# A change to a kernel

A Trainium2 kernel in Tile for eight cores. Each change is traced through the code before it is run; then its result is given, and at the end why.

## The inputs

From the reference program:

~~~python
kernel_name = 'mk_adj_resnorm_d2_adj_64_ac3c1c'
~~~

The reference program's inputs, by name, type and shape, before any split over the cores:

~~~text
x: bfloat16 [4096, 64]
adj: bfloat16 [4096, 4096]
L0_gnn_W1: bfloat16 [64, 64]
L0_gnn_wih1: bfloat16 [192, 64]
L0_gnn_whh1: bfloat16 [192, 64]
L0_gnn_bih1: bfloat16 [192]
L0_gnn_bhh1: bfloat16 [192]
L0_gnn_W2: bfloat16 [64, 64]
L0_gnn_wih2: bfloat16 [192, 64]
L0_gnn_whh2: bfloat16 [192, 64]
L0_gnn_bih2: bfloat16 [192]
L0_gnn_bhh2: bfloat16 [192]
L1_gnn_weight: bfloat16 [64, 64]
L1_gnn_bias: bfloat16 [64]
~~~

## The kernel

This version passes the check below.

~~~python
from concourse import mybir
import concourse.bass as bass
BF = mybir.dt.bfloat16
F32 = mybir.dt.float32
I16 = mybir.dt.int16
ALU = mybir.AluOpType
ACTF = mybir.ActivationFunctionType
GROUP = [list(range(8))]
W_SHIFT = float(2 ** 27)
EPS = 1e-5
def input_shard_spec():
    return {"adj": (("core_a", "core_b", "hbm"), None)}
def kernel(tc, ins, outs):
    nc = tc.nc
    ET = mybir.EngineType
    adj, x, out = ins["adj"], ins["x"], outs[0]
    with tc.sbuf_pool(name="cst", bufs=1) as cst, \
         tc.sbuf_pool(name="big", bufs=1) as big, \
         tc.sbuf_pool(name="wrk", bufs=2) as wrk, \
         tc.psum_pool(name="psw", bufs=3) as psw, \
         tc.psum_pool(name="psg", bufs=2) as psg, \
         tc.psum_pool(name="psr", bufs=3) as psr, \
         tc.manual_schedule(engines={ET.PE, ET.DVE, ET.Activation, ET.Pool, ET.SP}):
        halves = [slice(0, 64), slice(64, 128)]
        qs = [slice(0, 128), slice(128, 256)]
        adjT = [big.tile([128, 4, 512], BF, name=f"adjT{g}") for g in range(8)]
        wT = [big.tile([128, 4, 512], I16, name=f"wT{g}") for g in range(8)]
        xall = big.tile([128, 32, 64], BF, name="xall")
        ident8 = cst.tile([128, 128], BF, name="ident8")
        obc = cst.tile([128, 64], BF, name="obc")
        osum = cst.tile([1, 1], F32, name="osum")
        pace = cst.tile([128, 1], BF, name="pace")
        xown = cst.tile([128, 4, 64], BF, name="xown")
        ident = cst.tile([128, 128], BF, name="ident")
        mw = cst.tile([128, 128], BF, name="mw")
        nw = cst.tile([128, 512], BF, name="nw")
        mhalf = cst.tile([128, 2], F32, name="mhalf")
        ones1 = cst.tile([128, 128], BF, name="ones1")
        epst = cst.tile([128, 1], F32, name="epst")
        nident = cst.tile([128, 128], BF, name="nident")
        cmat = cst.tile([128, 64], BF, name="cmat")
        bias_n = cst.tile([128, 2, 64], BF, name="bias_n")
        bcol = cst.tile([128, 2, 2, 3], F32, name="bcol")
        brz = cst.tile([128, 2, 2], F32, name="brz")
        wg = cst.tile([128, 64], BF, name="wg")
        obias = cst.tile([1, 64], BF, name="obias")
        wl = cst.tile([128, 2, 64], BF, name="wl")
        wgc = cst.tile([128, 64], BF, name="wgc")
        wih_n = cst.tile([128, 2, 4, 64], BF, name="wih_n")
        whh_n = cst.tile([128, 2, 4, 64], BF, name="whh_n")
        wtb = cst.tile([128, 2, 3, 64], BF, name="wtb")
        fih = cst.tile([128, 2, 3, 128], BF, name="fih")
        whh = cst.tile([128, 2, 3, 128], BF, name="whh")
        ry = cst.tile([128, 2, 128], BF, name="ry")
        xT = cst.tile([128, 256], BF, name="xT")
        nxT = cst.tile([128, 256], BF, name="nxT")
        nh1T = cst.tile([128, 256], BF, name="nh1T")
        hall = [big.tile([128, 8, 2, 64], BF, name=f"hall{q}") for q in range(2)]
        sall = [big.tile([128, 8, 2, 64], BF, name=f"sall{q}") for q in range(2)]
        gat = [big.tile([32, 8, 4, 64], BF, name=f"gat{b}") for b in range(4)]
        def load_x(g):
            nc.gpsimd.dma_start(out=xall[:, 4 * g:4 * g + 4, :], in_=x[512 * g:512 * g + 512, :].rearrange("(c p) f -> p c f", p=128))
        def g0(name, l):
            return ins[f"L0_gnn_{name}{l + 1}"]
        def load_bias(e, j, name):
            e.dma_start(out=bias_n[3 * j:3 * j + 3, 0, :], in_=ins["L0_gnn_" + name][:].rearrange("(k g) -> k g", k=3))
        def load_adj(e, g):
            e.dma_start_transpose(out=adjT[g][:], in_=adj[:, 512 * g:512 * (g + 1)])
        def load_w(e, t, name, l):
            e.dma_start(out=t[0:48, l, :, :], in_=g0(name, l)[:, :].rearrange("(p c) d -> p c d", c=4))
        def w_gnn(e, l):
            load_w(e, wih_n, "wih", l)
            load_w(e, whh_n, "whh", l)
        nc.scalar.preload_act_table(ACTF.Sigmoid)
        for c in (2, 0):
            nc.sync.dma_start_transpose(out=adjT[7][:, c:c + 2, :], in_=adj[:, 3584 + 128 * c:3840 + 128 * c])
        nc.vector.memset(nw[:], -128.0)
        nc.vector.memset(mw[:], -128.0)
        nc.vector.memset(ident[:], 0.0)
        for t in (wih_n, whh_n, bias_n):
            nc.vector.memset(t[:], 0.0)
        for t in (wl, wg, cmat, wgc):
            nc.vector.memset(t[64:128], 0.0)
        w_gnn(nc.scalar, 0)
        load_adj(nc.sync, 6)
        load_adj(nc.sync, 5)
        for g in (4, 3, 2, 1):
            load_adj(nc.sync, g)
        for q in range(2):
            nc.sync.dma_start_transpose(out=adjT[0][:, :, 256 * q:256 * q + 256], in_=adj[256 * q:256 * q + 256, 0:512])
        load_x(7)
        load_x(6)
        nc.vector.memset(ones1[:], 1.0)
        nc.vector.memset(mhalf[:], -0.5)
        nc.vector.memset(epst[:], EPS)
        for t in (fih, whh, ry, obc, wtb):
            nc.vector.memset(t[:], 0.0)
        nc.gpsimd.affine_select(out=mw[:], in_=mw[:], compare_op=ALU.is_gt, fill=0.0, base=0,
                                pattern=[[-1, 128]], channel_multiplier=1)
        nc.gpsimd.affine_select(out=mw[:], in_=mw[:], compare_op=ALU.not_equal, fill=12800.0, base=0,
                                pattern=[[-1, 128]], channel_multiplier=1)
        nc.gpsimd.affine_select(out=ident[:], in_=ident[:], compare_op=ALU.not_equal, fill=1.0, base=0,
                                pattern=[[-1, 128]], channel_multiplier=1)
        for l in range(2):
            nc.gpsimd.dma_start(out=wl[0:64, l, :], in_=g0("W", l)[:, :])
        load_x(5)
        load_w(nc.gpsimd, wih_n, "wih", 1)
        load_w(nc.gpsimd, whh_n, "whh", 1)
        nc.gpsimd.dma_start(out=wg[0:64, :], in_=ins["L1_gnn_weight"][:, :])
        nc.gpsimd.dma_start(out=obias[:], in_=ins["L1_gnn_bias"][:].rearrange("(o g) -> o g", o=1))
        pid = nc.gpsimd.partition_id()
        load_x(4)
        load_x(3)
        load_x(2)
        for j, name in enumerate(("bih1", "bhh1", "bih2", "bhh2")):
            load_bias(nc.gpsimd, j, name)
        def load_late(g):
            if g == 4:
                nc.gpsimd.tensor_copy(pace[:], adjT[4][:, 0, 0:1])
                load_x(1)
                load_x(0)
                nc.gpsimd.tensor_copy(xown[:], xall[:, bass.ds(pid * 4, 4), :])
            if g == 4:
                for s in halves:
                    nc.gpsimd.tensor_copy(ry[s, 1, s], cmat[0:64, :])
        def mm(out, lhs, rhs, **kw):
            for s in halves:
                nc.tensor.matmul(out[s], lhs[:, s], rhs, **kw)
        def prep_weights():
            g_ps = psr.tile([64, 64], F32, name="g_ps", tag="r")
            nc.tensor.matmul(g_ps[:], wg[:], cmat[:], start=True, stop=True)
            nc.scalar.copy(wgc[0:64, :], g_ps[:])
            wt_ps = psr.tile([128, 256], F32, name="wt_ps", tag="r")
            h_ps = psr.tile([128, 4, 48], F32, name="h_ps", tag="r")
            mm(wt_ps[:, 0:64], wl[:].rearrange("p l d -> p (l d)"), ident[:, 0:64], start=True, stop=True)
            gv = wt_ps[:, 64:256].rearrange("p (c m) -> p c m", c=4)
            for dst, src in ((gv, wih_n), (h_ps, whh_n)):
                for c in range(4):
                    for l in range(2):
                        nc.tensor.matmul(dst[halves[l], c, :], src[:, l, c, :], ident[:, 0:48], start=True, stop=True)
            wtw = wrk.tile([128, 64], BF, name="wtw")
            nc.scalar.copy(wtw[:], wt_ps[:, 0:64])
            for l in range(2):
                nc.scalar.copy(wtb[halves[l], l, :, :].rearrange("p k (m c) -> p c k m", c=4), gv[halves[l]].rearrange("p c (k m) -> p c k m", k=3))
            yield
            f_ps = psr.tile([128, 2, 3, 64], F32, name="f_ps", tag="r")
            for s in halves:
                nc.tensor.matmul(f_ps[s, :, :, :], wtw[:], wtb[:], start=True, stop=True)
            c_ps = psr.tile([128, 64], F32, name="c_ps", tag="r")
            for s in halves:
                nc.tensor.matmul(c_ps[s, :], wgc[:], cmat[:], start=True, stop=True)
            for s in halves:
                nc.scalar.copy(fih[s, :, :, s], f_ps[s, :, :, :])
            hw = wrk.tile([128, 3, 64], BF, name="hw")
            nc.scalar.activation(hw[:].rearrange("p k (m c) -> p c k m", c=4), h_ps[:].rearrange("p c (k m) -> p c k m", k=3), ACTF.Copy, scale=-1.0)
            for s in halves:
                nc.scalar.activation(ry[s, 0, s], c_ps[s, :], ACTF.Copy, scale=8.0 * W_SHIFT)
            yield
            for l in range(2):
                for s in halves:
                    nc.gpsimd.tensor_copy(whh[s, l, :, s], hw[halves[l], :, :])
            yield
            yield
            nc.vector.tensor_copy(bias_n[:, 1, :], bias_n[:, 0, :])
            b_ps = psr.tile([128, 12], F32, name="b_ps", tag="r")
            mm(b_ps, bias_n[:].rearrange("k a b -> k (a b)"), ident[:, 0:12], start=True, stop=True)
            nc.vector.tensor_copy(bcol[:].rearrange("p l t k -> p (l t k)"), b_ps[:])
            nc.vector.tensor_tensor(brz[:], bcol[:, :, 0, 0:2], bcol[:, :, 1, 0:2], op=ALU.add)
            yield
        def prep_x():
            x_ps = psr.tile([128, 2, 128], BF, name="x_ps", tag="r")
            for b in range(4):
                nc.tensor.transpose(x_ps[halves[b % 2], b // 2, :], xown[:, b, :], ident[:])
            nc.scalar.activation(nxT[:], x_ps[:].rearrange("p q i -> p (q i)"), ACTF.Copy, scale=-1.0)
            nc.gpsimd.tensor_scalar(xT[:], nxT[:], -1.0, None, op0=ALU.mult)
            yield
        mask, runs = {}, {31: None}
        def w_mask(g, cs=slice(0, 4)):
            if cs.stop == 4:
                mask[g] = wrk.tile([128, 4, 512], BF, name="mask", bufs=5)
            nc.vector.tensor_scalar(mask[g][:, cs, :], adjT[g][:, cs, :], 0.0, None, op0=ALU.not_equal)
        def w_runs(hi, lo):
            for c in range(hi, lo - 1, -1):
                m = mask[c // 4][:, c % 4, :]
                if c == 31:
                    runs[30] = m
                elif c > 0:
                    r = wrk.tile([128, 512], BF, name="run", bufs=18)
                    for q in range(2):
                        nc.vector.tensor_tensor(r[:, 256 * q:256 * q + 256], runs[c][:, 256 * q:256 * q + 256], m[:, 256 * q:256 * q + 256], op=ALU.add)
                    runs[c - 1] = r[:]
        w_todo = list(range(31, -1, -1))
        w_open = []
        def w_pass(last, pool=None, tag="w"):
            if not last:
                c = w_todo.pop(0)
                w_open.append((c, (pool or psw).tile([128, 512], F32, name="pw", tag=tag)))
            c, pw = w_open[-1]
            if not last or runs[c] is not None:
                lhs, rhs = (nw, runs[c]) if last else (mw, mask[c // 4][:, c % 4, :])
                mm(pw, lhs, rhs, start=not last, stop=(last or runs[c] is None))
        def w_mm(n, *args, **kw):
            for _ in range(n):
                w_pass(False, *args, **kw)
                w_pass(True, *args, **kw)
        def w_ev(engines):
            for e in engines:
                c, pw = w_open.pop(0)
                dst = wT[c // 4][:, c % 4, :]
                if e == "A":
                    nc.scalar.activation(dst, pw[:], ACTF.Relu)
                else:
                    nc.vector.tensor_scalar(dst, pw[:], 0.0, None, op0=ALU.max)
        def fill(n):
            for _ in range(n):
                w_mm(1)
                w_ev("A")
        def new_sums(l):
            gp[l] = [psg.tile([128, 4, 128], F32, name="gp", tag="g") for q in range(2)]
            return [t[:, 3, :] for t in gp[l]]
        def step(mp, lhs, c, q, first=False, last=False):
            for h in range(2):
                o = 256 * q + 128 * h
                nc.tensor.matmul(mp[q][halves[h]], lhs, adjT[c // 4][:, c % 4, o:o + 128], start=first, stop=last, skip_group_check=True)
        hn, gp = [None, None], [None, None]
        def gates_u(l, uT):
            hn[l] = cst.tile([128, 256], BF, name=f"hn{l}")
            if l == 1:
                new_sums(1)
            for q in range(2):
                hn_ps = psr.tile([128, 128], F32, name="hn_ps", tag="r")
                mm(hn_ps, whh[:, l, 2, :], uT[:, qs[q]], start=True, stop=True)
                nc.scalar.activation(hn[l][:, qs[q]], hn_ps[:], ACTF.Identity, bias=bcol[:, l, 1, 2:3])
                for k in range(2):
                    mm(gp[l][q][:, k, :], whh[:, l, k, :], uT[:, qs[q]], start=(l == 1 and k == 0), stop=False, skip_group_check=True)
                yield
        class Gru:
            def __init__(self, l, mp, nuT):
                self.l, self.mp, self.nuT, self.st = l, mp, nuT, [{}, {}]
            def tile(self, q, name):
                self.st[q][name] = t = wrk.tile([128, 128], BF, name=f"{name}{q}")
                return t[:]
            def a(self, q, copy=nc.vector.tensor_copy):
                copy(self.tile(q, "a"), self.mp[q])
            def gates(self, q):
                for k in range(2):
                    self.gate(q, k)
            def gate(self, q, k):
                mm(gp[self.l][q][:, k, :], fih[:, self.l, k, :], self.st[q]["a"][:], start=False, stop=(k < 2), skip_group_check=True)
            def act(self, q, k):
                nc.scalar.activation(self.tile(q, "rzn"[k]), gp[self.l][q][:, k, :], ACTF.Sigmoid if k < 2 else ACTF.Tanh,
                                     bias=brz[:, self.l, k:k + 1] if k < 2 else bcol[:, self.l, 0, 2:3])
            def th_mult(self, q):
                nc.vector.tensor_tensor(self.tile(q, "th"), self.st[q]["r"][:], hn[self.l][:, qs[q]], op=ALU.mult)
            def th(self, q):
                self.gate(q, 2)
                mm(gp[self.l][q][:, 2, :], ident, self.st[q]["th"][:], start=False, stop=True, skip_group_check=True)
            def zpart(self, q, then=lambda: None):
                nza, z = self.tile(q, "nza"), self.st[q]["z"][:]
                nc.vector.tensor_scalar(self.tile(q, "zb"), z, -1.0, 1.0, op0=ALU.mult, op1=ALU.add)
                then()
                nc.vector.tensor_tensor(nza, z, self.nuT[:, qs[q]], op=ALU.mult)
                if self.l == 1:
                    nc.vector.tensor_tensor(self.tile(q, "xz"), xT[:, qs[q]], nza, op=ALU.subtract)
            def npart(self, q, between=lambda: None, dve=lambda: None, before=lambda: None):
                v = self.tile(q, "v")
                nc.vector.tensor_tensor(v, self.st[q]["n"][:], self.st[q]["zb"][:], op=ALU.mult)
                dve()
                if self.l == 1:
                    nc.vector.tensor_tensor(v, v, self.st[q]["nza"][:], op=ALU.max)
                rows = psr.tile([128, 128] if self.l == 0 else [128, 2, 2, 65], F32, name="rows", tag="r")
                dst = rows[:]
                if self.l == 1:
                    dst = rows[:, :, :, 0:64]
                    nc.vector.memset(rows[:, 1, :, 64:65], (64 * EPS) ** 0.5)
                first, mat0, mat1 = ("nza", nident[:], ident[:]) if self.l == 0 else ("xz", ryf, ryf)
                before()
                mm(dst, self.st[q][first], mat0, start=True, stop=False)
                between()
                mm(dst, v, mat1, start=False, stop=True)
                return rows
        ryf = ry[:].rearrange("p a b -> p (a b)")
        mp1 = new_sums(0)
        warm = psr.tile([128, 512], F32, name="warm", tag="r")
        for _ in range(6):
            nc.tensor.matmul(warm[:], nw[:, 0:128], nw[:], start=True, stop=True)
        stages = []
        w_load = {7: 4, 6: 4, 5: 3, 4: 2, 3: 2, 2: 2, 1: 0, 0: 0}
        def stage(n=1):
            for _ in range(n):
                while stages and next(stages[0], "end") == "end":
                    stages.pop(0)
        def first_product(g, cs=range(3, -1, -1)):
            for c in [4 * g + k for k in cs]:
                for q in range(2):
                    step(mp1, xall[:, c, :], c, q, first=(c == 31))
            if cs[-1] == 0:
                load_late(g)
        late = {5: prep_weights()}
        for g, columns in ((7, 4), (6, 4), (5, 4), (4, 4), (3, 2), (2, 2), (1, 1)):
            if g == 7:
                w_mask(7, slice(2, 4))
                w_runs(31, 30)
                w_mm(1)
                w_ev("A")
                columns -= 1
                first_product(7, (3, 2))
                w_mask(7, slice(0, 2))
                first_product(7, (1, 0))
                nc.vector.tensor_scalar(ident8[:], ident[:], 8.0, None, op0=ALU.mult)
                nc.vector.tensor_scalar(nident[:], ident[:], -1.0, None, op0=ALU.mult)
                nc.vector.tensor_scalar(cmat[0:64, :], ident[0:64, 0:64], -1.0 / 64, None, op0=ALU.add)
                w_runs(29, 28)
            else:
                if g == 6:
                    w_mask(6, slice(2, 4))
                    w_mask(6, slice(0, 2))
                else:
                    w_mask(g)
                first_product(g)
            if g in late:
                stages.append(late[g])
                stage()
            if g == 1:
                stages += [gates_u(0, nxT)]
                stage(2)
                break
            if 1 < g < 7:
                w_runs(4 * g + 3, 4 * g)
            for i in range(columns):
                fill(1)
                if i == (1 if g == 5 else 0):
                    stage()
                if (g, i) == (2, 0):
                    stages.append(prep_x())
                    stage(2)
        g1 = Gru(0, mp1, nxT)
        def last_product(q):
            for c in range(3, -1, -1):
                step(mp1, xall[:, c, :], c, q, last=(c == 0))
        last_product(0)
        g1.a(0)
        w_mm(1)
        w_ev("D")
        g1.gates(0)
        g1.act(0, 0)
        g1.act(0, 1)
        last_product(1)
        g1.a(1)
        g1.th_mult(0)
        w_mm(1)
        w_ev("A")
        w_mm(1)
        g1.gates(1)
        g1.zpart(0)
        w_runs(7, 6)
        fin = [wrk.tile([128, 64], BF, name=f"fin{b}") for b in range(4)]
        with tc.collective(replica_groups=GROUP, shared_outs=[t[:] for t in (*hall, *sall, *gat)], sems=8) as cc:
            def send(dst, src, i, pat, sizes=None):
                inc = cc.remote_dma_broadcast_einops(dst[:], src[:], remote_sem=cc.sems[i], repeat=pat, sizes=sizes)
                cc.wait_inc(cc.sems[i], inc, acquire=[dst[:]])
            def send1(q):
                snd = wrk.tile([128, 2, 64], BF, name=f"send1{q}")
                nc.scalar.activation(snd[:].rearrange("p h f -> p (h f)"), rows[:], ACTF.Relu)
                send(hall[q], snd, q, "R p h f -> S p R h f")
            def h1(q):
                nc.vector.tensor_tensor(nh1T[:, qs[q]], g1.st[q]["nza"][:], g1.st[q]["v"][:], op=ALU.subtract)
                nc.vector.tensor_scalar(nh1T[:, qs[q]], nh1T[:, qs[q]], 0.0, None, op0=ALU.min)
            g1.th(0)
            g1.act(0, 2)
            g1.act(1, 0)
            g1.act(1, 1)
            w_mm(1, psr, "r")
            rows = g1.npart(0, lambda: w_pass(False))
            send1(0)
            g1.th_mult(1)
            g1.zpart(1)
            g1.th(1)
            w_ev("D")
            g1.act(1, 2)
            w_pass(True)
            w_ev("A")
            w_pass(False)
            rows = g1.npart(1, between=lambda: w_pass(True))
            send1(1)
            w_ev("A")
            w_mm(1)
            h1(0)
            h1(1)
            stages += [gates_u(1, nh1T)]
            stage(2)
            w_ev("AA")
            w_runs(5, 4)
            nc.vector.tensor_reduce(osum[:], obias[:], axis=mybir.AxisListType.X, op=ALU.add)
            nc.vector.tensor_scalar(osum[:], osum[:], 1.0 / 64, None, op0=ALU.mult)
            nc.vector.tensor_scalar(obc[0:1, :], obias[:], osum[:], None, op0=ALU.subtract)
            w_mask(0)
            w_runs(3, 1)
            mp2 = [t[:, 3, :] for t in gp[1]]
            g2 = Gru(1, mp2, nh1T)
            def l2(q, t, at=None, then=None):
                for r in range(8):
                    for h in range(2):
                        step(mp2, hall[t][:, r, h, :], 4 * r + 2 * t + h, q, last=(t == 1 and r + h == 8))
                    if r == at:
                        then()
            def first_gates():
                g2.gates(0)
                g2.act(0, 0)
                g2.act(0, 1)
                g2.th_mult(0)
                g2.zpart(0)
            def first_n():
                g2.th(0)
                g2.act(0, 2)
            l2(0, 0)
            l2(0, 1)
            g2.a(0, nc.scalar.copy)
            l2(1, 0, 2, first_gates)
            l2(1, 1, 1, first_n)
            g2.a(1, nc.scalar.copy)
            x1 = [wrk.tile([128, 2, 64], BF, name=f"x1{q}") for q in range(2)]
            pre = []
            junk = wrk.tile([128, 65], F32, name="junk")
            def send_rows(q):
                yr, rs = pre[q]
                rsb = rs[:].unsqueeze(2).to_broadcast([128, 2, 64])
                snd = wrk.tile([128, 2, 64], BF, name=f"send2{q}")
                nc.vector.tensor_tensor(snd[:], yr[:, 0, :, :], rsb, op=ALU.mult)
                send(sall[q], snd, 2 + q, "R p h f -> S p R h f")
            def own_rows(q):
                yr, rs = pre[q]
                nc.vector.tensor_tensor(x1[q][:], yr[:, 1, :, :], rs[:].unsqueeze(2).to_broadcast([128, 2, 64]), op=ALU.mult)
            def stats(q, rows):
                rs = wrk.tile([128, 2], F32, name=f"rs{q}")
                for h in range(2):
                    nc.scalar.activation(junk[:], rows[:, 1, h, :], ACTF.Square, accum_out=rs[:, h:h + 1])
                if q == 0:
                    nc.gpsimd.tensor_tensor(rs[:], rs[:], mhalf[:], op=ALU.pow)
                else:
                    nc.scalar.activation(rs[:], rs[:], ACTF.Abs_reciprocal_sqrt)
                pre.append((rows[:, :, :, 0:64], rs))
            rows = g2.npart(0, before=lambda: w_pass(False))
            g2.gates(1)
            stats(0, rows)
            g2.act(1, 0)
            g2.act(1, 1)
            w_pass(True)
            w_mm(1)
            w_pass(False, psr, "r")
            g2.th_mult(1)
            g2.zpart(1, lambda: send_rows(0))
            g2.th(1)
            w_ev("A")
            g2.act(1, 2)
            nc.scalar.preload_act_table(ACTF.Abs_reciprocal_sqrt)
            w_pass(True)
            w_mm(1)
            rows = g2.npart(1, before=lambda: w_pass(False))
            own_rows(0)
            w_ev("DD")
            stats(1, rows)
            w_pass(True)
            send_rows(1)
            w_ev("AA")
            own_rows(1)
            assert not w_open and not w_todo, (w_open, w_todo)
            po = [psg.tile([128, 64], F32, name="po", tag="g") for b in range(2)] + [psr.tile([128, 64], F32, name="po", tag="r") for q in range(2)]
            def l3(b, q, rr=range(7, -1, -1)):
                for r in rr:
                    for h in range(2):
                        nc.tensor.matmul(po[b][:], wT[r][:, 2 * q + h, 128 * b:128 * b + 128].bitcast(BF), sall[q][:, r, h, :],
                                         start=False, stop=(q == 1 and r == 0 and h == 1))
            for b in range(4):
                nc.tensor.matmul(po[b][:], ones1[:], obc[:], start=True, stop=False)
                l3(b, 0, range(7, 0, -1))
            for b in range(4):
                l3(b, 0, (0,))
            for b in range(4):
                nc.tensor.matmul(po[b][:], ident8[:], x1[b // 2][:, b % 2, :], start=False, stop=False)
            for b in range(4):
                l3(b, 1)
                ss = wrk.tile([128, 1], F32, name=f"ss{b}")
                nc.scalar.activation(junk[:, 0:64], po[b][:], ACTF.Square, accum_out=ss[:])
                nc.scalar.activation(ss[:], ss[:], ACTF.Abs_reciprocal_sqrt, scale=1.0 / 64, bias=epst[:])
                if b < 3:
                    nc.vector.tensor_scalar(fin[b][:], po[b][:], ss[:], None, op0=ALU.mult)
                else:
                    nc.scalar.activation(fin[b][:], po[b][:], ACTF.Copy, scale=ss[:])
                send(gat[b], fin[b], 4 + b, "R (a c) f -> S a R c f", dict(c=4))
        ov = out[:, :].rearrange("(r b a c) f -> b a r (c f)", r=8, b=4, c=4)
        for b in range(4):
            nc.sync.dma_start(out=ov[b], in_=gat[b][:].rearrange("a r c f -> a r (c f)"))
~~~

## The check

Each version is built for the chip and then run in the instruction-level simulator with its race detector on. The run must end, and the outputs must be finite and agree with the reference within bounds. A version can fail by a data race, a semaphore race, a deadlock, NaN or inf, wrong values, a read of memory that it has not written, or a refusal by the build. The simulator fills memory that was never written with NaN and refuses most reads of bytes that still belong to an earlier tile. Tile gives a tile its slot at its first write; tiles of one tag take their slots in the order in which the code first writes them, while other ready work may be reordered; a deadlock over slots is found when the kernel is built.

## Change 1, to the kernel above

~~~diff
--- before.py
+++ after.py
@@ -160,8 +160,8 @@
                 for s in halves:
                     nc.gpsimd.tensor_copy(whh[s, l, :, s], hw[halves[l], :, :])
             yield
-            yield
             nc.vector.tensor_copy(bias_n[:, 1, :], bias_n[:, 0, :])
+            yield
             b_ps = psr.tile([128, 12], F32, name="b_ps", tag="r")
             mm(b_ps, bias_n[:].rearrange("k a b -> k (a b)"), ident[:, 0:12], start=True, stop=True)
             nc.vector.tensor_copy(bcol[:].rearrange("p l t k -> p (l t k)"), b_ps[:])
@@ -340,20 +340,19 @@
                 step(mp1, xall[:, c, :], c, q, last=(c == 0))
         last_product(0)
         g1.a(0)
+        w_runs(7, 6)
         w_mm(1)
-        w_ev("D")
         g1.gates(0)
         g1.act(0, 0)
+        g1.th_mult(0)
         g1.act(0, 1)
+        w_pass(False)
         last_product(1)
+        w_pass(True)
+        w_ev("A")
         g1.a(1)
-        g1.th_mult(0)
-        w_mm(1)
-        w_ev("A")
-        w_mm(1)
-        g1.gates(1)
+        g1.th(0)
         g1.zpart(0)
-        w_runs(7, 6)
         fin = [wrk.tile([128, 64], BF, name=f"fin{b}") for b in range(4)]
         with tc.collective(replica_groups=GROUP, shared_outs=[t[:] for t in (*hall, *sall, *gat)], sems=8) as cc:
             def send(dst, src, i, pat, sizes=None):
@@ -366,30 +365,32 @@
             def h1(q):
                 nc.vector.tensor_tensor(nh1T[:, qs[q]], g1.st[q]["nza"][:], g1.st[q]["v"][:], op=ALU.subtract)
                 nc.vector.tensor_scalar(nh1T[:, qs[q]], nh1T[:, qs[q]], 0.0, None, op0=ALU.min)
-            g1.th(0)
             g1.act(0, 2)
+            w_pass(False)
+            g1.gates(1)
             g1.act(1, 0)
             g1.act(1, 1)
-            w_mm(1, psr, "r")
-            rows = g1.npart(0, lambda: w_pass(False))
+            w_pass(True)
+            rows = g1.npart(0, lambda: w_pass(False, psr, "r"))
             send1(0)
             g1.th_mult(1)
             g1.zpart(1)
+            w_pass(True)
             g1.th(1)
+            g1.act(1, 2)
             w_ev("D")
-            g1.act(1, 2)
-            w_pass(True)
+            w_mm(1)
+            rows = g1.npart(1, lambda: w_pass(False))
+            send1(1)
             w_ev("A")
-            w_pass(False)
-            rows = g1.npart(1, between=lambda: w_pass(True))
-            send1(1)
+            w_pass(True)
             w_ev("A")
             w_mm(1)
             h1(0)
             h1(1)
             stages += [gates_u(1, nh1T)]
             stage(2)
-            w_ev("AA")
+            w_ev("AAA")
             w_runs(5, 4)
             nc.vector.tensor_reduce(osum[:], obias[:], axis=mybir.AxisListType.X, op=ALU.add)
             nc.vector.tensor_scalar(osum[:], osum[:], 1.0 / 64, None, op0=ALU.mult)
~~~

### Trace

**Step 1. The diff, in order.**
- `prep_weights`: the copy `bias_n[:, 1, :]` from `bias_n[:, 0, :]` moves above the fourth `yield`. The count of yields stays at five. It touches `bias_n` on the Vector engine.
- Before the collective: `w_runs(7, 6)` moves up behind `g1.a(0)`. `th_mult(0)` moves between the two sigmoids. One `w_mm(1)` splits into `w_pass(False)` and `w_pass(True)` around `last_product(1)`, with `w_ev("A")` after it. `th(0)` comes out of the collective and `gates(1)` goes into it. Tags touched: `run`, `w`, `g`.
- In the collective: the order of passes and evictions changes. One column takes tag `r` from inside `npart(0)`. The last eviction becomes `"AAA"`. Tags touched: `w`, `r`. No semaphore line changes.

**Step 2. Which column each pass acts on.** `w_pass(True)` takes `w_open[-1]` and `w_ev` pops the front, so a shifted pairing could finish or evict the wrong column. The loop uses 4+4+4+4+2+2 = 20 columns, 31 to 12, all evicted, so the tail starts at 11. The new trips are:
- `w_mm(1)`: 11 complete, open [11].
- `w_pass(False)`: open [11,10]. `w_pass(True)` closes 10. `w_ev("A")` evicts 11, open [10].
- `w_pass(False)`: [10,9]. `w_pass(True)` closes 9.
- Inside `npart(0)`: [10,9,8], with 8 on tag `r`. `w_pass(True)` closes 8.
- `w_ev("D")` evicts 10. `w_mm(1)`: 7 complete, [9,8,7].
- Inside `npart(1)`: [9,8,7,6]. `w_ev("A")` evicts 9. `w_pass(True)` closes 6. `w_ev("A")` evicts 8, [7,6].
- `w_mm(1)`: 5 complete, [7,6,5]. `w_ev("AAA")` empties the list.

Every evicted column had its closing pass earlier in the text. The old tail also ended with 5 evicted and 4 next, so the later passes and the final assert meet the same state.

**Step 3. Do the runs exist?** Columns 11 to 7 need `runs[11]` to `runs[7]`. These come from `w_runs(4 * g + 3, 4 * g)` for g down to 2, whose last trip, c = 8, writes `runs[7]`. Columns 6 and 5 need `runs[6]` and `runs[5]`, written by `w_runs(7, 6)` from `mask[1]`, which `w_mask(1)` made in the g = 1 trip. The `run` tiles are 29 down to 7, which is 23, so these two are numbers 24 and 25 in 18 slots. They need the slots of `runs[24]` and `runs[23]`, whose columns were multiplied in the loop. Moving the call earlier asks for no release that lies ahead.

**Step 4. Slots of tag `w`, three buffers.** Could an allocation wait for an eviction written after it?
- At 9, tiles 11 (evicted), 10 and 9 fit.
- At 7, the live ones are 9 and 7, since `w_ev("D")` on 10 stands before `w_mm(1)`.
- At 6, the live ones are 9, 7 and 6: exactly three.
- At 5, 9 was evicted by the `"A"` after `send1(1)`, leaving 7, 6 and 5.

Peak three, each release ahead of its reuse. That eviction of 9 stands on the Scalar queue after `send1(1)`'s activation, which needs the second matmuls of `npart(1)`. Those precede column 5 on the Tensor queue, so no cycle forms.

**Step 5. Slots of tag `r`, three buffers.** The earlier `hn_ps` tiles were read by their activations. `npart(0)` takes `rows`, first written before `between()`, then column 8 takes the second. `send1(0)` reads the first `rows`. `npart(1)` needs one more while 8 is live: at most three even if the first is not yet free. `gates_u(1)` then asks for two `hn_ps` tiles. `send1(0)`, `send1(1)` and the eviction of 8 all stand before it. The `"AAA"` left behind that stage holds only `w` tiles, so it blocks nothing there.

**Step 6. Gate operands.**
- `th_mult(0)` needs `r`, written by `act(0, 0)` just above, and `hn[0]`, from `gates_u(0)`.
- `th(0)` needs `a` and `th`, both written before it.
- `zpart(0)` needs `z` from `act(0, 1)`, above it.
- `gates(1)` follows `a(1)`. `act(1, 0)` and `act(1, 1)` precede `th_mult(1)` and `zpart(1)`, and `th(1)` precedes `act(1, 2)`.
- `npart(0)` reads `n`, `zb` and `nza`; `act(0, 2)` and `zpart(0)` come first. `npart(1)` has the same three ready.
- `rows` is assigned before each `send1(q)`.

**Step 7. Accumulation in the `g` banks.** Does the earlier `th(0)` meet wrong written-bits? Each `gp[0]` bank is cleared on its quadrants by `start=first` at c = 31; all of layer 0's later writes there have `start=False`. Columns 256 to 383 of bank q = 0 are first written by `gate(0, 2)`, so the bits are clear and it overwrites, then `ident` adds `th`. This matches the Trainium skill's PSUM page on flag-less matmuls. `gates(1)` and `last_product(1)` use the other bank.

**Step 8. Bank collisions.** `th(0)` writes the bank that `act(0, 0)` and `act(0, 1)` read, and the skill's PSUM page says such overlap is an error even on disjoint columns. Both activations are earlier accesses to the same tile, and Tile's bank tracker serializes two engines on one bank within a tensor. Column 8 and `rows` are two live tiles and never share a bank, so opening 8 between the two halves of the `rows` sum clears no bit of that sum.

**Step 9. Cross-queue order.** The Vector order is a(0), runs, `th_mult(0)`, a(1), `zpart(0)`. The Tensor order is 11, gates(0), 10's first pass, `last_product(1)`, 10's second pass, `th(0)`. The Scalar order is act(0,0), act(0,1), evict 11, act(0,2). `th_mult(0)` waits for act(0,0), which waits for gates(0), and a(1) waits for `last_product(1)`: all point backward.

**Step 10. `bias_n`.** The copy now runs one stage earlier. Its sources are the memset and the four `load_bias` transfers, all traced ahead of the loop; Tile puts the wait on the copy. Those transfers sit on the GpSimd queue behind work that needs only early memsets, so the Vector engine can stall but not for ever. `b_ps` follows a stage later, and `brz` is still made before `act(0, 0)`, since the stage count is unchanged.

**Step 11. Weighing.** No semaphore, shape, dtype or operand memory changes, and no tile is added. The riskiest access is column 6's `w` slot with three live tiles; `w_ev("D")` on column 10, before `w_mm(1)`, closes it. The forecast is that the version passes.

Verdict before the run: it passes the check (chance of passing: 95 in 100).

### Result

The version passed the check.

## Why change 1 passed

A near version was refused by the build:

~~~text
AssertionError: ([(0, AP(tensor=Tile(name='pw_1032', shape=VecI64([128, 512]), dtype=dt.float32, base_partition=0, manual_sbuf_range=None, manual_base_name=None, donated_from=None), offset=0, ap=[[512, 128], [1, 512]], const_val=None, runtime_checks=(), dep_tracking_offset=None))], [])
~~~

From that version to this one:

~~~diff
--- before.py
+++ after.py
@@ -391,5 +391,5 @@
             stages += [gates_u(1, nh1T)]
             stage(2)
-            w_ev("AA")
+            w_ev("AAA")
             w_runs(5, 4)
             nc.vector.tensor_reduce(osum[:], obias[:], axis=mybir.AxisListType.X, op=ALU.add)
~~~

The easiest thing to break is the count of evictions. The tail opens seven columns, 11 down to 5, and must evict seven, because the unchanged code after it opens five more (4 to 0) and evicts exactly five: `"A"`, `"DD"`, `"AA"`. The rule comes from the code: `w_ev` pops the front of `w_open`, and `assert not w_open and not w_todo` demands that nothing stays open.

In this version the tail's evictions are `"A"` (11), `"D"` (10), `"A"` (9), `"A"` (8) and `"AAA"` (7, 6, 5), seven in all. With `"AA"` column 5 stays open. Each later eviction then takes a column one higher than intended: `"A"` takes 5, `"DD"` take 4 and 3, `"AA"` take 2 and 1. Column 0 is left. The message shows exactly this: `w_open` holds one entry with column 0, tile `pw_1032`, and `w_todo` is `[]`. The third letter of `"AAA"` is the only differing line.

In the kernel before the change `"AA"` sufficed because `"D"`, `"A"`, `"D"`, `"A"` and `"A"` had already evicted 11 to 7.

Slots hold too: at column 6 tag `w` has 9, 7 and 6 live, with 10 evicted by the `w_ev("D")` ahead of `w_mm(1)`.

The trace in hindsight. The forecast was right. Step 2 decided it: it walked `w_open` column by column, ended with `"AAA"` emptying the list, and compared that state with the final assert. The near version's message confirms that count. Steps 4 and 5 recount correctly: at most three live tiles on each of tags `w` and `r`. Step 3's 23 `run` tiles, with the two new ones numbers 24 and 25, also agree with the code. The passing run settles the doubts about slot order, the earlier `th(0)` and the earlier `bias_n` copy in the simulator; a run on a chip is not run.

To carry over. When a change regroups open, close and evict calls on a shared first-in list, replay the list item by item through the changed region and check that it hands the unchanged code the same open set as before. Then check that the live tiles fit the pool at each opening.
